# A change to a kernel

A Trainium2 kernel in raw Bass. Each change is traced through the code before it is run; then its result is given, and at the end why.

## The inputs

From the reference program:

~~~python
kernel_name = 'mk_flamingo_gated_d1_seqx_r2_1afa08'
~~~

The reference program's inputs, by name, type and shape:

~~~text
x: float32 [4, 2048, 512]
ctx_1024: float32 [4, 77, 512]
g_xattn: float32 [1]
g_ffn: float32 [1]
L0_xattn_ln_gamma: float32 [512]
L0_xattn_ln_beta: float32 [512]
L0_xattn_w_q: float32 [512, 1024]
L0_xattn_w_kv: float32 [512, 2048]
L0_xattn_w_out: float32 [1024, 512]
L0_xattn_b_out: float32 [512]
L0_xattn_gate: float32 [1]
L0_ffn_gate_w: float32 [10, 512]
L0_ffn_gate_b: float32 [10]
L0_ffn_expert_w: float32 [8, 512, 512]
L0_ffn_expert_b: float32 [8, 512]
~~~

## The kernel

This version passes the check below. Parts that the changes do not touch are left out, as marked.

~~~python
from contextlib import ExitStack
import concourse.bass as bass
from concourse import mybir
from concourse.alu_op_type import AluOpType as ALU
F32 = mybir.dt.float32
F16 = mybir.dt.float16
I32 = mybir.dt.int32
U32 = mybir.dt.uint32
ACT = mybir.ActivationFunctionType
AX_X = mybir.AxisListType.X
P = 128
D = 512
DT = D // P
HEADS = 16
DH = 64
INNER = HEADS * DH
PAIRS = INNER // P
BATCH = 4
SEQ = 2048
KEYS = 77
TOKENS = BATCH * SEQ
TILES = TOKENS // P
TPB = SEQ // P
COLS = HEADS * KEYS
KT = -(-COLS // P)
# ... lines 26 to 28 left out
BANK_HEADS = (6, 5, 5)
HEAD0 = (0, 6, 11)
PT_GROUPS = ((0, 4), (4, 8), (8, 10))
EPS = 1e-5
EXPERTS = 8
GATES = EXPERTS + 2
TOP_K = 2
# ... lines 36 to 39 left out
TABLE_ROWS = TABLE_TILES * P
# ... lines 41 to 53 left out
PRODUCTS = ((0, 0), (0, 1), (1, 0))
REGION = DT * 2 * COLS
# ... lines 56 to 58 left out
def load_u(engine, u_sb, u_dram, b, g):
# ... lines 60 to 62 left out
    yield engine.dma_start(u_sb[:, k0:whole], u[k0 * P:whole * P].rearrange("(k p) l n -> p k l n", p=P))
    if k1 == KT:
        first = (KT - 1) * P
        yield engine.dma_start(u_sb[0:LAST, KT - 1], u[first:COLS, 0:1].broadcast_to([LAST, 2, D]))
        yield engine.dma_start(u_sb[LAST:P, KT - 1, 0], u[first:first + ROOM, 1])
        yield engine.dma_start(u_sb[LAST:LAST_LO, KT - 1, 1], u[first + ROOM:COLS, 1])
class Rows:
    def __init__(self, stack, nc):
        def sb(name, shape, dt=F32):
            return stack.enter_context(nc.sbuf_tensor(name, shape, dt))
        def sem(name):
            return stack.enter_context(nc.semaphore(name))
# ... lines 75 to 84 left out
        self.z_parts = sb("z_parts", [P, 2, 2, D], F16)
        self.zT = sb("zT", [P, 2, 2, DT, P], F16)
        self.gate_parts = sb("gate_parts", [P, DT, 2, GATES], F16)
# ... lines 88 to 95 left out
        self.spread_ready = sem("spread_ready")
        self.rstd_ready = sem("rstd_ready")
        self.z_ready = sem("z_ready")
        self.affine_done = sem("affine_done")
# ... lines 100 to 108 stand in the diff
    MEASURED, NORMALIZED, SPLIT, TURNED, THIRD = 2, 5, 9, 13, 15
    C_SCALE, W16, V_SCALE = 16.0, 64.0, 16.0
    K_SCALE, WQ_SCALE = 2.0, M_SCALE * DH ** -0.5 / 2.0
    KV_CHUNKS, WQ_CHUNKS, WOUT_CHUNKS = 4, 2, 2
    PER_CHUNK = PAIRS // WOUT_CHUNKS
    PAIR_KEYS = 2 * KEYS
    TWOS = PAIRS // 2
    KD = KT // 2
    NU = BATCH * KD
    CK = BATCH * KEYS
    HALVES = (slice(0, DH), slice(DH, P))
    SEQ = [("ctx", n) for n in range(DT // 2)] + [("k", n) for n in range(TWOS)] + [("gates", 0)]
    SEQ += [("wq", n) for n in range(TWOS)]
    SEQ += [("v", n) for n in range(TWOS)] + [("m", n) for n in range(PAIRS)]
    for n in range(NU):
        SEQ += [("u", n)]
        SEQ += [("m", PAIRS + k) for k in range(n * (DT - 1) * PAIRS // NU, (n + 1) * (DT - 1) * PAIRS // NU)]
    AT = {job: n for n, job in enumerate(SEQ)}
    with ExitStack() as stack:
        def sb(name, shape, dt=F32):
            return stack.enter_context(nc.sbuf_tensor(name, shape, dt))
        def sem(name):
            return stack.enter_context(nc.semaphore(name))
        CHUNK = 2 * DT * D
# ... lines 133 to 135 left out
        def as_raw(chunk):
            return chunk.bitcast(F32).rearrange("p (t n) -> p t n", t=DT)
        def as_parts(chunk):
            return chunk.rearrange("p (l t n) -> p l t n", l=2, t=DT)
        k_parts = arena[:, 0:2 * PAIRS * CK].rearrange("p (l m c) -> p l m c", l=2, m=PAIRS)
# ... lines 141 to 144 left out
        ctxT = arena[:, at:at + 2 * DT * CK].rearrange("p (l t c) -> p l t c", l=2, t=DT)
        at = REGION // 2 + CHUNK
        fill = arena[:, at:at + 2 * FILL * 4].bitcast(F32).rearrange("p (r w) -> p r w", w=4)
        ones_row = arena[0:1, at + 2 * FILL * 4:at + 2 * FILL * 4 + KEYS]
        lent = u_sb[:].rearrange("p k l n -> p (k l n)")
        ctx_sb = lent[0:KEYS, 0:2 * BATCH * D].bitcast(F32).rearrange("p (b d) -> p b d", b=BATCH)
        raw_wout = lent[:, 0:2 * PAIRS * D].bitcast(F32).rearrange("p (m n) -> p m n", m=PAIRS)
        at = 2 * PAIRS * D
# ... lines 153 to 155 left out
        wout_parts = sb("wout_parts", [P, PAIRS, 2, D], F16)
        u_stage = sb("u_stage", [P, US, 2, 2, D], F16)
        wq_parts = sb("wq_parts", [P, 2, PAIRS, D], F16)
        bias_parts = sb("bias_parts", [1, 2, D], F16)
# ... lines 160 to 166 stand in the diff
        wq_in = [sem(f"wq_in{i}") for i in range(WQ_CHUNKS)]
        wout_in = [sem(f"wout_in{i}") for i in range(WOUT_CHUNKS)]
        small_in = sem("small_in")
        gate_rows_in = sem("gate_rows_in")
# ... lines 171 to 182 left out
        hi_ready = sem("hi_ready")
        lo_ready = sem("lo_ready")
# ... lines 185 to 192 left out
        def head_of(to, h):
            return to[:, :, h * KEYS:(h + 1) * KEYS]
        def job(what, n):
            bank = banks[AT[what, n] % NB]
            keys = bank[:, :, 0:CK]
# ... lines 198 to 202 left out
            if what == "gates":
                return [(row.gate_parts[:, :, 0, :], row.gate_parts[:, :, 1, :],
                         bank[:, 0, 0:DT * GATES].rearrange("p (t g) -> p t g", t=DT), G_SCALE)]
            if what == "wq":
                return [(wq_parts[:, 0, two], wq_parts[:, 1, two], bank[:], WQ_SCALE)]
            if what == "v":
                return [(head_of(v_block[half, 0], 4 * n + 2 * k + a), head_of(v_block[half, 1], 4 * n + 2 * k + a),
                         bank[half, k, 0:CK].rearrange("p (b j) -> p b j", b=BATCH), V_SCALE / (C_SCALE * W16))
                        for k in range(2) for a, half in enumerate(HALVES)]
            if what == "m":
                t, m = divmod(n, PAIRS)
                hi, lo = (m_all[:, :, t, part, m * PAIR_KEYS:(m + 1) * PAIR_KEYS].rearrange("p b (a j) -> p a b j", a=2)
# ... lines 215 to 217 left out
            to = u_sb[:, two] if q is None else u_stage[:, q % US]
            return [(to[:, :, 0], to[:, :, 1], bank[:], u_gain[:])]
        def u_pieces(n):
# ... lines 221 to 227 left out
            return [(stage[:, 0], u_sb[:, k]),
                    (stage[0:LAST, 1, 0:1].broadcast_to([LAST, 2, D]), u_sb[0:LAST, k + 1]),
                    (stage[0:ROOM, 1, 1], u_sb[LAST:P, k + 1, 0]),
                    (stage[ROOM:LAST, 1, 1], u_sb[LAST:LAST_LO, k + 1, 1])]
        def u_stores(slot, last):
            return 16 * sum(len(u_pieces(n)) for n in range(NU) if staged(n) in range(slot, last + 1, US))
        row.u_stores = [u_stores(s, NU) for s in range(US)]
        block = stack.enter_context(nc.Block())
        @block.sync
        def _(sp):
            def load_columns(to, src, c, signal):
                sp.dma_start(to, src[:, c * D:(c + 1) * D].rearrange("(t p) n -> p t n", p=P)).then_inc(signal, 16)
            sp.dma_start(ident[:], identity).then_inc(ident_in, 16)
# ... lines 241 to 245 left out
            sp.dma_start(gate_rows[:], gate_w).then_inc(gate_rows_in, 16)
# ... lines 247 to 251 left out
            sp.dma_start(gates[:, 2:3], g_ffn.rearrange("(a b) -> a b", a=1).broadcast_to([P, 1])).then_inc(small_in, 16)
            sp.dma_start(bias[:], b_out.rearrange("(a d) -> a d", a=1)).then_inc(small_in, 16)
            sp.wait_ge(product_ready, AT["ctx", DT // 2 - 1] + 1)
# ... lines 255 to 259 left out
            sp.dma_start(table.rearrange("(p c r) w -> p c (r w)", p=P, c=FILLS),
                         fill.rearrange("p r w -> p (r w)").unsqueeze(1).broadcast_to([P, FILLS, FILL * 4]),
                         ).then_inc(table_clear, 16)
            sp.dma_start(row.gamma[:], ln_gamma.rearrange("(a d) -> a d", a=1).broadcast_to([P, D])).then_inc(
                row.affine_in, 16)
            sp.dma_start(row.beta[:], ln_beta.rearrange("(a d) -> a d", a=1).broadcast_to([P, D])).then_inc(
                row.affine_in, 16)
            for i in range(2):
                sp.dma_start(row.x_ln[:, i, :], x_in[i * P:(i + 1) * P, :]).then_inc(row.x_ln_in[i], 16)
            for n in range(NU):
                if staged(n) is not None:
                    sp.wait_ge(hi_ready, AT["u", n] + 1)
                    sp.wait_ge(lo_ready, AT["u", n] + 1)
                if n == NORMALIZED:
                    for i in range(2):
# ... lines 275 to 284 stand in the diff
            sp.wait_ge(u_stored[0], u_stores(0, 0))
            sp.wait_ge(table_clear, 16)
        @block.tensor
        def _(pe):
            def bank(n):
                if n >= NB:
                    pe.wait_ge(hi_ready, n - NB + 1)
                    pe.wait_ge(lo_ready, n - NB + 1)
                return banks[n % NB]
            def turn_ctx(n, out):
                for t in range(2):
                    for b in range(BATCH):
                        last = pe.transpose(out[:, t, b * KEYS:(b + 1) * KEYS],
                                            ctx_sb[:, b, (2 * n + t) * P:(2 * n + t + 1) * P], ident[0:KEYS, 0:KEYS])
                return last
            def project(m, out):
                c, col = divmod(m * P, D)
                for h in range(2):
                    pe.wait_ge(kvw_hi_ready, 2 * c + h + 1)
                    pe.wait_ge(kvw_lo_ready, 2 * c + h + 1)
                    for k in range(2):
                        for t in range(2 * h, 2 * h + 2):
                            for wp, cp in PRODUCTS:
                                last = pe.matmul(out[:, k, 0:CK], kvw_parts[c][:, wp, t, col + k * P:col + (k + 1) * P],
                                                 ctxT[:, cp, t, :], start=(t == 0 and (wp, cp) == PRODUCTS[0]),
                                                 stop=(t == DT - 1 and (wp, cp) == PRODUCTS[-1]))
                return last
            def turn_gates(out):
                pe.wait_ge(gate_rows_in, 16)
                for t in range(DT):
                    last = pe.transpose(out[:, 0, t * GATES:(t + 1) * GATES], gate_rows[:, t * P:(t + 1) * P],
                                        ident[0:GATES, 0:GATES])
                return last
            def turn_wq(n, out):
                c, col = divmod(2 * n * P, D)
                pe.wait_ge(wq_in[c], 16)
                for k in range(2):
                    for t in range(DT):
                        last = pe.transpose(out[:, k, t * P:(t + 1) * P], raw_wq[c][:, t, col + k * P:col + (k + 1) * P],
                                            ident[:])
                return last
            def multiply_m(n, out):
                t, m = divmod(n, PAIRS)
                for wp, kp in PRODUCTS:
                    for a, half in enumerate(HALVES):
                        last = pe.matmul(out[:, a, 0:CK], wq_parts[half, wp, m, t * P:(t + 1) * P], k_parts[half, kp, m, :],
                                         start=((wp, kp) == PRODUCTS[0]), stop=((wp, kp) == PRODUCTS[-1]))
                return last
            def multiply_u(n, out):
# ... lines 334 to 337 left out
                for k in range(2 * j, 2 * j + 2):
# ... lines 339 to 343 left out
                    for m in range((keys - 1) // PAIR_KEYS, k * P // PAIR_KEYS - 1, -1):
                        mine = P if (m + 1) * PAIR_KEYS >= keys else (m + 1) * PAIR_KEYS - k * P
                        for vp, wp in PRODUCTS:
                            last = pe.matmul(out[0:mine, k - 2 * j, :], v_block[:, vp, b, k * P:k * P + mine],
                                             wout_parts[:, m, wp, :],
                                             start=((vp, wp) == PRODUCTS[0]), stop=((vp, wp) == PRODUCTS[-1]))
                            if k == 0 and (vp, wp) == PRODUCTS[0]:
# ... lines 351 to 356 stand in the diff
                out = bank(at)
                if what == "ctx":
                    last = turn_ctx(n, out)
                elif what == "k":
                    if n == 0:
                        pe.wait_ge(hi_ready, AT["ctx", DT // 2 - 1] + 1)
                        pe.wait_ge(lo_ready, AT["ctx", DT // 2 - 1] + 1)
# ... lines 364 to 368 left out
                elif what == "v":
                    last = project(PAIRS + 2 * n, out)
                elif what == "m":
                    if n < PAIRS:
                        pe.wait_ge(hi_ready, AT["wq", n // 2] + 1)
                        pe.wait_ge(lo_ready, AT["wq", n // 2] + 1)
                    last = multiply_m(n, out)
                else:
                    if n == 0:
                        pe.wait_ge(hi_ready, AT["v", TWOS - 1] + 1)
# ... lines 379 to 384 stand in the diff
        ORDER = [step for job_ in SEQ for step in [job_] + AFTER.get(job_, [])]
        @block.scalar
        def _(act):
            act.wait_ge(row.half_ready, 1)
            act.activation(tanh_half[:], row.minus_half[:], ACT.Tanh)
            for what, n in ORDER:
# ... lines 391 to 395 left out
                if what == "wout":
                    pairs = slice(n * PER_CHUNK, (n + 1) * PER_CHUNK)
                    act.wait_ge(wout_in[n], 16)
                    act.mul(wout_parts[:, pairs, 0, :], raw_wout[:, pairs], W16).then_inc(wout_hi_ready, 1)
# ... lines 400 to 409 left out
                if what == "u":
                    if n == 0:
                        act.wait_ge(gain_ready, 1)
                    if n == SPLIT:
                        for i in range(2):
                            act.wait_ge(row.affine_done, i + 1)
                            act.copy(row.z_parts[:, i, 0, :], row.z[:, i, :]).then_inc(row.z_hi_ready, 1)
# ... lines 417 to 419 left out
                act.wait_ge(product_ready, AT[what, n] + 1)
                for hi, lo, sums, scale in job(what, n):
                    last = act.activation(hi, sums, ACT.Copy, scale=scale)
                last.then_inc(hi_ready, 1)
        @block.vector
        def _(dve):
# ... lines 426 to 435 left out
            dve.memset(ones16[:], 1.0)
            dve.wait_ge(ident_in, 16)
            dve.tensor_copy(ident16[:], ident[:])
            for what, n in ORDER:
# ... lines 440 to 476 left out
                dve.wait_ge(hi_ready, AT[what, n] + 1)
# ... lines 478 to 482 left out
                last.then_inc(lo_ready, 1)
        @block.gpsimd
        def _(pool):
# ... lines 486 to 489 left out
            for c in range(WOUT_CHUNKS):
                pairs = slice(c * PER_CHUNK, (c + 1) * PER_CHUNK)
                pool.wait_ge(wout_hi_ready, c + 1)
                pool.tensor_scalar(raw_wout[:, pairs], raw_wout[:, pairs], W16, None, ALU.mult).then_inc(wout_scaled, 1)
                pool.wait_ge(wout_scaled, c + 1)
                pool.tensor_tensor(wout_parts[:, pairs, 1, :], raw_wout[:, pairs], wout_parts[:, pairs, 0, :],
# ... lines 496 to 500 left out
            for i in range(2):
                pool.wait_ge(row.z_hi_ready, i + 1)
                pool.tensor_tensor(row.z_parts[:, i, 1, :], row.z[:, i, :], row.z_parts[:, i, 0, :],
                                   ALU.subtract).then_inc(row.z_lo_ready, 1)
# ... lines 505 to 516 stand in the diff
        gamma, beta, x_ln, z, z_parts, zT = ln.gamma, ln.beta, ln.x_ln, ln.z, ln.z_parts, ln.zT
        stats, moments, spread, rstd, minus_half = ln.stats, ln.moments, ln.spread, ln.rstd, ln.minus_half
        gate_parts, ffn_gain = ln.gate_parts, ln.ffn_gain
        x_res = sb("x_res", [P, 2, D])
        top = sb("top", [P, 2, HEADS])
        less = sb("less", [P, 2, HEADS])
        minus_scale = sb("minus_scale", [P, BANK_HEADS[0]])
# ... lines 524 to 534 left out
        yT = sb("yT", [P, 2, 2, DT, P], F16)
# ... lines 536 to 557 left out
        row = sb("row", [P, GROUP * TOP_K])
# ... lines 559 to 561 left out
        tile_whole = sb("tile_whole", [P, GROUP * TOP_K], I32)
        tile_f = sb("tile_f", [P, GROUP * TOP_K])
        part_f = sb("part_f", [P, GROUP * TOP_K])
        kept = sb("kept", [P, GROUP, TOP_K])
# ... lines 566 to 574 stand in the diff
        totals = routing[:, RANK0 + GROUP * TOP_K * EXPERTS:RANK0 + (GROUP + 1) * TOP_K * EXPERTS]
        w_in = [sem(f"w_in{s}") for s in range(2)]
        w_hi_ready = sem("w_hi_ready")
        w_lo_ready = sem("w_lo_ready")
        u_in = [sem(f"u_in{g}") for g in range(len(PT_GROUPS))]
        x_ln_in, zT_in = ln.x_ln_in, ln.zT_in
        stats_ready, moments_ready, spread_ready, rstd_ready = (
            ln.stats_ready, ln.moments_ready, ln.spread_ready, ln.rstd_ready)
        z_ready, affine_done, z_hi_ready, z_lo_ready = ln.z_ready, ln.affine_done, ln.z_hi_ready, ln.z_lo_ready
# ... lines 584 to 590 stand in the diff
        pT_hi_in = [sem(f"pT_hi_in{s}") for s in range(2)]
        pT_lo_in = [sem(f"pT_lo_in{s}") for s in range(2)]
        inverse_ready = sem("inverse_ready")
        p_ready = sem("p_ready")
# ... lines 595 to 627 left out
        def live(i):
            return not isinstance(i, int) or 0 <= i < TILES
        def later(i, n):
            return not isinstance(i, int) or i >= n
        def live_group(g):
            return not isinstance(g, int) or 0 <= g < GROUPS
        def run(engine, step, tail):
            first, last = 3 * GROUP, TILES - GROUP
            for i in range(first):
                step(i, i % 2, i // GROUP, i % GROUP)
            with engine.Fori(0, (last - first) // GROUP) as r:
                for k in range(GROUP):
                    step(GROUP * r + first + k, k % 2, r + first // GROUP, k)
# ... lines 641 to 646 left out
        def side(g):
            return 1 if isinstance(g, int) and g == GROUPS - 2 else 0
        def landed(i, s):
            return 8 * (i - s) + 16
        def w_half(i, s, part):
            at = part * D + s * (D // 2)
            return w_parts[:, bass.ds(i // 2, 1), at:at + D // 2].rearrange("p a n -> p (a n)")
        def rows(tensor, i):
            return tensor[bass.ds(i * P, P), :]
        block = stack.enter_context(nc.Block())
        @block.sync
        def _(sp):
            def load_x_ln(i, s):
                sp.dma_start(x_ln[:, s, :], rows(x_in, i)).then_inc(x_ln_in[s], 16)
            def load_x_res(i, s):
                sp.dma_start(x_res[:, s, :], rows(x_in, i)).then_inc(x_res_in[s], 16)
            def load_w(i, s):
                if later(i, 2):
                    sp.wait_ge(w_lo_ready, i - 1)
                w_rows = expert_w.rearrange("e (t p) (h n) -> (e t) h p n", p=P, h=2)
                sp.dma_start(w_raw[:, s, :], w_rows[bass.ds(i // 2, 1), s].rearrange("a p n -> (a p) n")).then_inc(
                    w_in[s], 16)
            def turn_z(i, s):
                sp.wait_ge(z_hi_ready, i + 1)
                sp.nop(nofuse=True)
                sp.wait_ge(z_lo_ready, i + 1)
                sp.nop(nofuse=True)
                if later(i, 2):
                    sp.wait_ge(scores_ready, 3 * (i - 1))
                    sp.nop(nofuse=True)
                sp.dma_start_transpose(out=zT[:, s].rearrange("p l t q -> p (l t) q"),
                                       in_=z_parts[:, s].rearrange("p l d -> p (l d)")).then_inc(zT_in[s], 16)
# ... lines 679 to 697 left out
                sp.nop(nofuse=True)
                sp.dma_start_transpose(out=pT[:, s, 1], in_=p_parts[:, 1]).then_inc(pT_lo_in[s], 16)
            def store(i, s):
                sp.wait_ge(x_out_ready, i + 1)
# ... lines 702 to 708 stand in the diff
                if live(i - 2):
                    if later(i, 4):
                        sp.wait_ge(x_out_ready, i - 3)
                    load_x_res(i - 2, s)
# ... lines 713 to 724 left out
            def batch(b, first=False, last=False):
                i0 = b * TPB
                step(i0, 0)
                if first:
                    for u_stored, stores in zip(ln.u_stored, ln.u_stores):
# ... lines 730 to 732 left out
                if first:
                    for i in range(2, 6):
                        step(i, i % 2)
                else:
                    for g in range(len(PT_GROUPS)):
                        sp.wait_ge(u_read, 3 * i0 + g - 2)
                        sp.nop(nofuse=True)
                        for load in load_u(sp, u_sb, u_dram, b, g):
                            load.then_inc(u_in[g], 16)
                with sp.Fori(2 if first else 0, TPB // 2 - 3) as q:
# ... lines 743 to 747 left out
            batch(0, first=True)
# ... lines 749 to 754 left out
            sp.dma_start(expert_bias[:], expert_b.rearrange("(a e) d -> a e d", a=1).broadcast_to(
                [P, EXPERTS, D])).then_inc(bias_in, 16)
# ... lines 757 to 759 left out
        def _(pe):
            def score(i, s, banks):
                if 0 in banks:
                    pe.wait_ge(zT_in[s], landed(i, s))
                for k in banks:
                    if later(i, 2):
                        pe.wait_ge(exp_ready, 3 * (i - 2) + k + 1)
                    n, c0 = BANK_HEADS[k] * KEYS, HEAD0[k] * KEYS
                    for t in range(DT):
                        for zp, mp in PRODUCTS:
                            m = m_all[:, bass.ds(i // TPB, 1), t, mp, c0:c0 + n].rearrange("p a c -> p (a c)")
                            last = pe.matmul(scores[s][k][:, 0:n], zT[:, s, zp, t, :], m,
                                             start=(t == 0 and (zp, mp) == PRODUCTS[0]),
                                             stop=(t == DT - 1 and (zp, mp) == PRODUCTS[-1]))
                    last.then_inc(scores_ready, 1)
            def mix_values(i, s):
# ... lines 776 to 778 left out
                for g, (k0, k1) in enumerate(PT_GROUPS):
                    if later(i, TPB):
                        pe.wait_ge(u_in[g], (64 if k1 == KT else 16) * (i // TPB))
                    for k in range(k0, min(k1, KT - 1)):
                        for pp, up in PRODUCTS:
                            last = pe.matmul(mix[:], pT[:, s, pp, k, :], u_sb[:, k, up, :],
                                             start=(k == 0 and (pp, up) == PRODUCTS[0]), stop=False)
                    if k1 == KT:
                        for part, n in ((0, P), (1, LAST_LO)):
                            last = pe.matmul(mix[:], pT[0:n, s, part, KT - 1, :], u_sb[0:n, KT - 1, part, :],
# ... lines 789 to 792 left out
            def turn_last(i, s):
                pe.wait_ge(y_ready, i + 1)
                pe.wait_ge(exp_ready, 3 * TILES)
                for t in range(DT):
                    last = pe.transpose(turned[:, t, :], y[:, s, t * P:(t + 1) * P], ident[:])
                last.then_inc(y_turned, 1)
            def gate(i, s, q, turn):
                if isinstance(i, int) and i == TILES - 1:
# ... lines 801 to 808 left out
                bank = gate_bank[:, turn].rearrange("p l g -> p (l g)")
                for t in range(DT):
                    pe.matmul(bank, yT[:, s, 0, t, :], gate_parts[:, t].rearrange("p l g -> p (l g)"), start=(t == 0),
                              stop=False)
                    last = pe.matmul(bank[:, 0:GATES], yT[:, s, 1, t, :], gate_parts[:, t, 0, :], start=False,
                                     stop=(t == DT - 1))
                last.then_inc(gate_summed, 1)
            def rank(g):
# ... lines 817 to 821 left out
                pe.matmul(rank_bank, ones16[:], placed[:].unsqueeze(1).broadcast_to([P, GROUP, TOP_K * EXPERTS]),
                          start=False, stop=False)
                for t in range(GROUP - 1):
                    last = pe.matmul(rank_bank[:, t + 1:], ones16[:], onehot[:, t:t + 1].broadcast_to(
# ... lines 826 to 837 stand in the diff
                    gate(i - 4, s, q, turn)
            def tail(i, s, turn):
                if live(i - 2):
                    mix_values(i - 2, s)
# ... lines 842 to 848 left out
                if i == TILES + GROUP - 1:
                    rank(GROUPS - 1)
                    pe.wait_ge(placed_ready, GROUPS + 1)
                    pe.matmul(totals, ones16[:], placed[:], start=True, stop=True).then_inc(counted, 1)
            run(pe, step, tail)
        @block.scalar
        def _(act):
            def split_z(i, s):
                act.wait_ge(affine_done, i + 1)
                if later(i, 2):
                    act.wait_ge(zT_in[s], landed(i - 2, s))
                    act.nop(nofuse=True)
                act.copy(z_parts[:, s, 0, :], z[:, s, :]).then_inc(z_hi_ready, 1)
            def exponent(i, s, k):
# ... lines 863 to 865 left out
                for h in range(HEAD0[k], HEAD0[k] + BANK_HEADS[k]):
                    at = (h - HEAD0[k]) * KEYS
                    last = act.activation(expd[:, s, h * KEYS:(h + 1) * KEYS], scores[s][k][:, at:at + KEYS], ACT.Exp,
# ... lines 869 to 890 left out
                act.activation(w_half(i, s, 0), w_raw[:, s, :], ACT.Copy, scale=W_SCALE).then_inc(w_hi_ready, 1)
            def exponent_gap(g):
                act.wait_ge(gap_ready, g + 1)
                act.activation(ratio[:], gap[:], ACT.Exp).then_inc(ratio_ready, 1)
# ... lines 895 to 903 stand in the diff
                if live(i - 3):
                    split_y(i - 3, 1 - s)
                if live(i):
                    exponent(i, s, 2)
# ... lines 908 to 924 left out
            act.wait_ge(bias_in, 16)
            act.mul(expert_bias[:], expert_bias[:], W_SCALE)
        @block.vector
        def _(dve):
# ... lines 929 to 936 left out
            def normalize(i, s):
                if later(i, 2):
                    dve.wait_ge(z_lo_ready, i - 1)
# ... lines 940 to 946 left out
            def less_top(i, s, k):
                h0, nh = HEAD0[k], BANK_HEADS[k]
                bank = scores[s][k][:, 0:nh * KEYS].rearrange("p (h j) -> p h j", h=nh)
                dve.wait_ge(scores_ready, 3 * i + k + 1)
                dve.tensor_reduce(top[:, s, h0:h0 + nh], bank, AX_X, ALU.max).then_inc(top_ready, 1)
# ... lines 952 to 954 left out
            def probabilities(i, s):
# ... lines 956 to 959 left out
                dve.scalar_tensor_tensor(e, e, P_SCALE, inverse[:, s].unsqueeze(2).broadcast_to([P, HEADS, KEYS]),
# ... lines 961 to 1075 left out
            def place_3(g):
                if later(g, 1) and side(g) == 0:
                    dve.wait_ge(listing.scattered[0], 16 * GROUP * TOP_K * (g - side(g - 1)))
# ... lines 1079 to 1101 left out
            def place_6(g):
                after(g, 11)
                dve.tensor_tensor(placed[:], placed[:], hot_sum[:], ALU.add).then_inc(placed_ready, 1)
# ... lines 1105 to 1263 left out
            dve.memset(placed[:], 0.0).then_inc(placed_ready, 1)
# ... lines 1265 to 1268 left out
            listing.find_tiles(dve, 0).then_inc(listing.listed, 1)
        @block.gpsimd
        def _(pool):
# ... lines 1272 to 1274 left out
            def z_low(i, s):
                pool.wait_ge(z_hi_ready, i + 1)
                pool.tensor_tensor(z_parts[:, s, 1, :], z[:, s, :], z_parts[:, s, 0, :], ALU.subtract).then_inc(
# ... lines 1278 to 1338 left out
class Listing:
    def __init__(self, stack, nc):
        def sb(name, shape, dt=F32):
            return stack.enter_context(nc.sbuf_tensor(name, shape, dt))
# ... lines 1343 to 1358 left out
        self.scattered = [stack.enter_context(nc.semaphore(f"scattered{n}")) for n in range(3)]
        self.done = stack.enter_context(nc.semaphore("list_done"))
        self.listed = stack.enter_context(nc.semaphore("listed"))
        self.steps = 0
    def scatter(self, pool, table, side, t, k, signal):
        pool.indirect_dma_start(table, bass.IndirectOffsetOnAxis(
# ... lines 1365 to 1374 left out
        last, n = self.tiles_f, 1
        for to in self.ends:
# ... lines 1377 to 1396 left out
class Choice:
    def __init__(self, stack, nc, k, x_got, sum_got, yT_banks, out_banks):
        def sem(name):
            return stack.enter_context(nc.semaphore(f"{name}_{k}"))
        def sb(name, shape, dt):
            return stack.enter_context(nc.sbuf_tensor(f"{name}_{k}", shape, dt))
# ... lines 1403 to 1406 left out
        self.yT_bank, self.out_bank = yT_banks, out_banks
# ... lines 1408 to 1410 left out
        self.y_hi_ready = sem("y_hi_ready")
        self.y_lo_ready = sem("y_lo_ready")
        self.yT_summed = sem("yT_summed")
        self.expert_summed = sem("expert_summed")
# ... lines 1415 to 1421 stand in the diff
    TURNS = 3
    with ExitStack() as stack:
        def sb(name, shape, dt=F32):
            return stack.enter_context(nc.sbuf_tensor(name, shape, dt))
        y = sb("expert_y", [P, TURNS, D], F32)
        biased = sb("biased", [P, TURNS, D], F32)
# ... lines 1428 to 1435 stand in the diff
        early_x = sb("early_x", [P, EARLY, 1], I32)
        early_sum = sb("early_sum", [P, EARLY, 1], I32)
        early_ready = stack.enter_context(nc.semaphore("early_ready"))
        early_sum_in = [stack.enter_context(nc.semaphore(f"early_sum_in{s}")) for s in range(EARLY)]
# ... lines 1440 to 1446 stand in the diff
        FIRST = 2
        def entries(k, r):
            if k == 0:
                return entry_in[0], 16 * (FIRST + R * r)
# ... lines 1451 to 1454 left out
        def later(j, n):
            return not isinstance(j, int) or j >= n
        def first_pass(r):
            return isinstance(r, int) and r == 0
        def buffer(s):
            return s % R % TURNS
# ... lines 1461 to 1481 left out
        block = stack.enter_context(nc.Block())
        @block.sync
        def _(sp):
            spots = table.rearrange("(p t) w -> p t w", p=P)
            def fetch(k, r, places, signals):
                for s, (place, signal) in enumerate(zip(places, signals)):
                    sp.dma_start(slots[:, k, r * R + s, :],
                                 spots[:, bass.ds(place, 1), :].rearrange("p a w -> p (a w)")).then_inc(signal, 16)
            def places(k, r):
                row = listing.tile_at[0:1, k, r * R:(r + 1) * R]
                return nc.values_load_multi_w_load_instructions(row, (sp.engine,), min_val=0, max_val=TABLE_TILES - 1,
                                                                skip_runtime_bounds_check_because="find_tiles clamps it")[1]
            sp.wait_ge(listing.listed, 1)
            first = places(0, 0)
            sp.wait_ge(listing.scattered[0], 16 * TOP_K * (TILES - 2 * GROUP))
            sp.wait_ge(listing.scattered[1], 16 * 2 * GROUP)
            fetch(0, 0, first, FIRST * entry_in[0:1] + (R - FIRST) * entry_in[1:2])
            for r in range(1, PASSES):
                sp.wait_ge(entry_in[0], 16 * (FIRST + R * (r - 1)))
                fetch(0, r, places(0, r), R * entry_in[0:1])
                if r == 1:
                    sp.wait_ge(listing.listed, 2)
                    sp.wait_ge(listing.scattered[2], 16 * 2 * GROUP)
# ... lines 1505 to 1511 left out
        def _(pool):
            def gather(signal, to, source, rows):
                pool.indirect_dma_start(to, None, source, bass.IndirectOffsetOnAxis(ap=rows, axis=0),
                                        bounds_check=source.shape[0] - 1, oob_is_err=False).then_inc(signal, 16)
# ... lines 1516 to 1541 left out
            for c in choices:
                def step(r, s, live, _):
                    if live(LEAD) and not (c.k == 0 and first_pass(r) and s + LEAD < LEAD):
                        _, place, j = at(r, s, LEAD)
                        gathers(c, place, j)
                    if live(-1):
                        _, place, j = at(r, s, -1)
# ... lines 1549 to 1558 left out
        def _(pe):
# ... lines 1560 to 1584 left out
            for c in choices:
# ... lines 1586 to 1590 left out
                if c.k == 1:
                    pe.wait_ge(listing.listed, 2)
                tiles = run(pe, c, step, 1, uses_experts=True)
        @block.scalar
        def _(act):
            def high_y(c, j, s):
# ... lines 1597 to 1599 left out
                act.copy(yT[:, s, 0], c.yT_bank[s][:]).then_inc(c.y_hi_ready, 1)
# ... lines 1601 to 1608 left out
            def clear(ring, n):
                act.activation(ring, ones16[:, 0:1].broadcast_to([P, n]), ACT.Copy, scale=0.0).then_inc(cleared, 1)
# ... lines 1611 to 1625 left out
        def _(dve):
# ... lines 1627 to 1638 left out
            def low_y(c, j, s):
# ... lines 1640 to 1642 left out
                dve.tensor_tensor(yT[:, s, 1], c.yT_bank[s][:], yT[:, s, 0], ALU.subtract).then_inc(c.y_lo_ready, 1)
            def weigh_bias(c, r, s, j, e):
# ... lines 1645 to 1650 left out
                dve.scalar_tensor_tensor(biased[:, buffer(s), :],
                                         expert_bias[:, bass.ds(e, 1), :].rearrange("p a n -> p (a n)"), own[:, 1:2],
                                         c.sum_got[:, s, :], ALU.mult, ALU.add).then_inc(c.biased_ready, 1)
            def name_out(c, r, s, j, first_tiles):
# ... lines 1655 to 1660 left out
                own = slots[:, c.k, bass.ds(j, 1), 0:1].rearrange("p a b -> p (a b)")
# ... lines 1662 to 1666 left out
            def finish(c, r, s, j):
                own = slots[:, c.k, bass.ds(j, 1), 1:2].rearrange("p a b -> p (a b)")
# ... lines 1669 to 1671 left out
                dve.scalar_tensor_tensor(result[:, s, :], c.out_bank[buffer(s)][:], own, biased[:, buffer(s), :],
# ... lines 1673 to 1677 left out
            listing.find_tiles(dve, 1).then_inc(listing.listed, 1)
# ... lines 1679 to 1700 left out
def flamingo_block(nc, x, ctx_1024, g_xattn, g_ffn, L0_xattn_ln_gamma, L0_xattn_ln_beta, L0_xattn_w_q,
                   L0_xattn_w_kv, L0_xattn_w_out, L0_xattn_b_out, L0_xattn_gate, L0_ffn_gate_w, L0_ffn_gate_b,
                   L0_ffn_expert_w, L0_ffn_expert_b, identity, out):
    x_in = x.rearrange("b s d -> (b s) d")
    x_final = out.rearrange("b s d -> (b s) d")
    u_dram = nc.dram_tensor("u_dram", [BATCH, COLS, 2, D], F16, kind="Internal").ap()
    comb = nc.dram_tensor("comb", [TOKENS, 2 * D], F32, kind="Internal").ap()
    table = nc.dram_tensor("table", [TABLE_ROWS, 4], F32, kind="Internal").ap()
    with ExitStack() as stack:
        ident = stack.enter_context(nc.sbuf_tensor("ident", [P, P], F32))
        ident16 = stack.enter_context(nc.sbuf_tensor("ident16", [P, P], F16))
        ones16 = stack.enter_context(nc.sbuf_tensor("ones16", [P, P], F16))
        placed = stack.enter_context(nc.sbuf_tensor("placed", [P, TOP_K * EXPERTS], F16))
        arena = stack.enter_context(nc.sbuf_tensor("arena", [P, REGIONS * REGION], F16))
        m_all = arena[:, REGION:].rearrange("p (b t l c) -> p b t l c", b=BATCH, t=DT, l=2)
# ... lines 1716 to 1735 stand in the diff
def kernel(**inputs):
    import numpy as _np
    import concourse.bacc as _bacc
    from concourse import mybir as _mybir
# ... lines 1740 to 1744 left out
    for name, a in given:
        arrays[f"in_{name}_dram"] = a
        args.append(nc.dram_tensor(f"in_{name}_dram", a.shape, _mybir.dt.from_np(a.dtype), kind="ExternalInput").ap())
# ... lines 1748 to 1751 left out
~~~

## The check

Each version is built for the chip and then run in the instruction-level simulator with its race detector on. The run must end, and the outputs must be finite and agree with the reference within bounds. A version can fail by a data race, a semaphore race, a deadlock, NaN or inf, wrong values, a read of memory that it has not written, or a refusal by the build. The simulator fills memory that was never written with NaN and refuses most reads of bytes that still belong to an earlier tile.

## Change 1, to the kernel above

~~~diff
--- before.py
+++ after.py
@@ -100,9 +100,11 @@
         self.z_hi_ready = sem("z_hi_ready")
         self.z_lo_ready = sem("z_lo_ready")
         self.zT_in = [sem(f"zT_in{s}") for s in range(2)]
+        self.scores_ready = sem("scores_ready")
 def fold_context(nc, ident, identity, ident16, ones16, wq, wkv, wout, b_out, gate, g_xattn, ctx, arena, m_all, u_dram,
-                 u_sb, table, x_in, ln_gamma, ln_beta, gate_w, g_ffn, row):
+                 u_sb, table, x_in, ln_gamma, ln_beta, gate_w, g_ffn, row, pairs):
     NB = 4
+    SCORE_PAIR = 3
     US = FOLD_SLOTS
     FILL = 66
     FILLS = TABLE_TILES // FILL
@@ -160,7 +162,7 @@
         gates, tanhs = row.gates, row.tanhs
         u_gain = sb("u_gain", [P, 1])
         tanh_half = sb("tanh_half", [P, 1])
-        banks = [stack.enter_context(nc.psum_tensor(f"fold{i}", [P, 2, 512], F32)) for i in range(NB)]
+        banks = pairs
         ident_in = sem("ident_in")
         ctx_in = sem("ctx_in")
         kv_in = [sem(f"kv_in{i}") for i in range(KV_CHUNKS)]
@@ -275,10 +277,12 @@
                         sp.wait_ge(row.z_ready, i + 1)
                         sp.dma_start(row.x_ln[:, i, :], x_in[(i + 2) * P:(i + 3) * P, :]).then_inc(row.x_ln_in[i], 16)
                 if n == TURNED:
-                    sp.wait_ge(row.z_hi_ready, 1)
-                    sp.wait_ge(row.z_lo_ready, 1)
-                    sp.dma_start_transpose(out=row.zT[:, 0].rearrange("p l t q -> p (l t) q"),
-                                           in_=row.z_parts[:, 0].rearrange("p l d -> p (l d)")).then_inc(row.zT_in[0], 16)
+                    for i in range(2):
+                        sp.wait_ge(row.z_hi_ready, i + 1)
+                        sp.wait_ge(row.z_lo_ready, i + 1)
+                        sp.dma_start_transpose(out=row.zT[:, i].rearrange("p l t q -> p (l t) q"),
+                                               in_=row.z_parts[:, i].rearrange("p l d -> p (l d)")).then_inc(
+                                                   row.zT_in[i], 16)
                 if staged(n) is not None:
                     for piece, to in u_pieces(n):
                         sp.dma_start(to, piece).then_inc(u_stored[staged(n) % US], 16)
@@ -351,6 +355,18 @@
                                 for part in range(2):
                                     pe.matmul(out[0:KEYS, 0, :], ones_row, bias_parts[:, part], start=False, stop=False)
                 return last
+            def first_scores(k):
+                pair = -(-(HEAD0[k] + BANK_HEADS[k]) // 2)
+                need = max(AT["m", (DT - 1) * PAIRS + pair - 1] + 1, len(SEQ) - (len(SEQ) - 1 - SCORE_PAIR) % NB)
+                pe.wait_ge(hi_ready, need)
+                pe.wait_ge(lo_ready, need)
+                n, c0 = BANK_HEADS[k] * KEYS, HEAD0[k] * KEYS
+                for t in range(DT):
+                    for zp, mp in PRODUCTS:
+                        last = pe.matmul(banks[SCORE_PAIR][:, k, 0:n], row.zT[:, 0, zp, t, :], m_all[:, 0, t, mp, c0:c0 + n],
+                                         start=(t == 0 and (zp, mp) == PRODUCTS[0]),
+                                         stop=(t == DT - 1 and (zp, mp) == PRODUCTS[-1]))
+                last.then_inc(row.scores_ready, 1)
             pe.wait_ge(ident_in, 16)
             pe.wait_ge(ctx_in, 16)
             for at, (what, n) in enumerate(SEQ):
@@ -379,6 +395,9 @@
                         pe.wait_ge(lo_ready, AT["v", TWOS - 1] + 1)
                     last = multiply_u(n, out)
                 last.then_inc(product_ready, 1)
+            pe.wait_ge(row.zT_in[0], 16)
+            for k in range(2):
+                first_scores(k)
         AFTER = {("ctx", DT // 2 - 1): [("kvw", 0), ("kvw", 1), ("kvw", 2), ("kvw", 3)], ("k", 2): [("kvw", 4), ("kvw", 5)],
                  ("wq", 1): [("kvw", 6), ("kvw", 7)], ("wq", 3): [("wout", 0)], ("v", 0): [("gains", 0)],
                  ("v", 1): [("wout", 1)]}
@@ -505,12 +524,10 @@
             pool.wait_ge(row.spread_ready, 3)
             pool.tensor_tensor(row.rstd[:, 0], row.spread[:, 0], row.minus_half[:], ALU.pow).then_inc(row.rstd_ready, 1)
 def attend(nc, ident, ident16, x_in, u_dram, m_all, u_sb, comb, gate_b,
-           ln, table, placed, ones16, expert_w, w_parts, listing, expert_b, expert_bias, bias_in):
+           ln, table, placed, ones16, expert_w, w_parts, listing, expert_b, expert_bias, bias_in, banks):
     with ExitStack() as stack:
         def sb(name, shape, dt=F32):
             return stack.enter_context(nc.sbuf_tensor(name, shape, dt))
-        def psum(name, shape, dt=F32):
-            return stack.enter_context(nc.psum_tensor(name, shape, dt))
         def sem(name):
             return stack.enter_context(nc.semaphore(name))
         w_raw = sb("w_raw", [P, 2, D // 2])
@@ -566,9 +583,8 @@
         kept_sum = sb("kept_sum", [P, GROUP])
         kept_div = sb("kept_div", [P, GROUP])
         kept_inv = sb("kept_inv", [P, GROUP])
-        scores = [[psum(f"scores{s}_{k}", [P, 512]) for k in range(3)] for s in range(2)]
-        mix = psum("mix", [P, D])
-        routing = psum("routing", [P, 512])
+        scores = [[banks[6], banks[7], banks[0]], banks[1:4]]
+        mix, routing = banks[4:6]
         gate_bank = routing[:, 0:RANK0].rearrange("p (t l g) -> p t l g", t=GROUP, l=2)
         turned = scores[0][0][:].rearrange("p (t q) -> p t q", t=DT)
         rank_bank = routing[:, RANK0:RANK0 + GROUP * TOP_K * EXPERTS].rearrange("p (t e) -> p t e", t=GROUP)
@@ -584,7 +600,7 @@
         x_res_in = [sem(f"x_res_in{s}") for s in range(2)]
         stored = [sem(f"stored{s}") for s in range(2)]
         const_ready = sem("const_ready")
-        scores_ready = sem("scores_ready")
+        scores_ready = ln.scores_ready
         top_ready = sem("top_ready")
         less_ready = sem("less_ready")
         exp_ready = sem("exp_ready")
@@ -702,7 +718,7 @@
                 sp.dma_start(rows(comb, i).rearrange("q (l d) -> q l d", l=2),
                              x_out[:, s, :].unsqueeze(1).broadcast_to([P, 2, D])).then_inc(stored[s], 16)
             def step(i, s):
-                if live(i + 1):
+                if live(i + 1) and not (isinstance(i, int) and i == 0):
                     turn_z(i + 1, 1 - s)
                 if live(i - 4) and not (isinstance(i, int) and i - 4 == TILES - 1):
                     turn_y(i - 4, s)
@@ -826,12 +842,13 @@
                         [P, GROUP - 1 - t, TOP_K * EXPERTS]), start=False, stop=(t == GROUP - 2))
                 last.then_inc(rank_summed, 1)
             def step(i, s, q, turn):
-                if live(i):
+                first = isinstance(i, int) and i == 0
+                if live(i) and not first:
                     score(i, s, (0,))
                 if turn == 2 and live_group(q - 2):
                     rank(q - 2)
                 if live(i):
-                    score(i, s, (1, 2))
+                    score(i, s, (2,) if first else (1, 2))
                 if live(i - 2):
                     mix_values(i - 2, s)
                 if live(i - 4):
@@ -895,9 +912,12 @@
             def step(i, s, q, turn):
                 if live(i - 1):
                     split_p(i - 1, 1 - s)
+                first = isinstance(i, int) and i == 0
+                if first:
+                    split_z(i + 2, s)
                 if live(i):
                     exponent(i, s, 0)
-                if live(i + 2):
+                if live(i + 2) and not first:
                     split_z(i + 2, s)
                 if live(i):
                     exponent(i, s, 1)
@@ -1415,7 +1435,7 @@
         self.biased_ready = sem("biased_ready")
         self.result_ready = sem("result_ready")
         self.put = [sem(f"put{s}") for s in range(RING)]
-def run_experts(nc, ident, ones16, w_parts, slots, expert_bias, bias_in, got_rings, comb, x_final, table, listing):
+def run_experts(nc, ident, ones16, w_parts, slots, expert_bias, bias_in, got_rings, comb, x_final, table, listing, banks):
     R = RING
     EARLY = 4
     LEAD = 4
@@ -1428,8 +1448,8 @@
         result = sb("result", [P, R, D], F32)
         yT = sb("expert_yT", [P, TURNS, 2, DT, P], F16)
         w_of = w_parts.rearrange("p (e t) x -> p e t x", t=DT)
-        yT_banks = [stack.enter_context(nc.psum_tensor(f"yT_bank{s}", [P, DT, P], F32)) for s in range(TURNS)]
-        out_banks = [stack.enter_context(nc.psum_tensor(f"out_bank{s}", [P, D], F32)) for s in range(TURNS)]
+        yT_banks = [bank.rearrange("p (t q) -> p t q", t=DT) for bank in banks[0:TURNS]]
+        out_banks = banks[TURNS:2 * TURNS]
         one_ring, two_ring = got_rings
         choices = [Choice(stack, nc, 0, one_ring, one_ring, yT_banks, out_banks),
                    Choice(stack, nc, 1, two_ring[:, :, 0], two_ring[:, :, 1], yT_banks, out_banks)]
@@ -1440,7 +1460,7 @@
         halves = comb.rearrange("n (l d) -> (n l) d", l=2)
         tile_expert, inner_passes = listing.tile_expert, listing.inner_passes
         cleared = stack.enter_context(nc.semaphore("cleared"))
-        spare_bank = stack.enter_context(nc.psum_tensor("spare_bank", [P, D], F32))
+        spare_bank = banks[2 * TURNS]
         warmed = stack.enter_context(nc.semaphore("warmed"))
         WARM = 14
         entry_in = [stack.enter_context(nc.semaphore(f"entry_in{n}")) for n in range(2)]
@@ -1716,20 +1736,22 @@
         w_parts = arena[:, 0:EXPERTS * DT * W_STEP].rearrange("p (e x) -> p e x", x=W_STEP)
         u_sb = stack.enter_context(nc.sbuf_tensor("u_sb", [P, KT, 2, D], F16))
         row = Rows(stack, nc)
+        pairs = [stack.enter_context(nc.psum_tensor(f"banks{n}", [P, 2, 512], F32)) for n in range(4)]
+        banks = [pair[:, n, :] for pair in pairs for n in range(2)]
         fold_context(nc, ident, identity, ident16, ones16, L0_xattn_w_q, L0_xattn_w_kv, L0_xattn_w_out, L0_xattn_b_out, L0_xattn_gate,
                      g_xattn, ctx_1024, arena, m_all, u_dram, u_sb, table,
-                     x_in, L0_xattn_ln_gamma, L0_xattn_ln_beta, L0_ffn_gate_w, g_ffn, row)
+                     x_in, L0_xattn_ln_gamma, L0_xattn_ln_beta, L0_ffn_gate_w, g_ffn, row, pairs)
         listing = Listing(stack, nc)
         bias_in = stack.enter_context(nc.semaphore("bias_in"))
         expert_bias = u_sb[:].rearrange("p k l n -> p (k l n)")[:, 0:2 * EXPERTS * D].bitcast(F32).rearrange(
             "p (e n) -> p e n", e=EXPERTS)
         attend(nc, ident, ident16, x_in, u_dram, m_all, u_sb, comb,
                L0_ffn_gate_b, row, table, placed, ones16, L0_ffn_expert_w, w_parts, listing, L0_ffn_expert_b, expert_bias,
-               bias_in)
+               bias_in, banks)
         slots = stack.enter_context(nc.sbuf_tensor("slots", [P, TOP_K, LIST, 4], F32))
         got_rings = [stack.enter_context(nc.sbuf_tensor("one_ring", [P, RING, D], F32)),
                      stack.enter_context(nc.sbuf_tensor("two_ring", [P, RING, 2, D], F32))]
-        run_experts(nc, ident, ones16, w_parts, slots, expert_bias, bias_in, got_rings, comb, x_final, table, listing)
+        run_experts(nc, ident, ones16, w_parts, slots, expert_bias, bias_in, got_rings, comb, x_final, table, listing, banks)
 _INS = ['x', 'ctx_1024', 'g_xattn', 'g_ffn', 'L0_xattn_ln_gamma', 'L0_xattn_ln_beta', 'L0_xattn_w_q',
         'L0_xattn_w_kv', 'L0_xattn_w_out', 'L0_xattn_b_out', 'L0_xattn_gate', 'L0_ffn_gate_w', 'L0_ffn_gate_b',
         'L0_ffn_expert_w', 'L0_ffn_expert_b']
~~~

### Trace

1. The hunks, in order.
- `Rows`: `scores_ready` becomes a semaphore shared by `fold_context` and `attend`.
- `fold_context`: takes `pairs`, `SCORE_PAIR = 3`, `banks = pairs`.
- Fold SP at `n == TURNED`: transposes slots 0 and 1 of `z_parts` into `zT`, one increment each on `zT_in[i]`.
- Fold PE: `first_scores(k)`, k = 0, 1, writes `pairs[3][:, k]`, reads `zT[:, 0]` and `m_all[:, 0]`, increments `scores_ready`.
- `attend`: `scores = [[b6, b7, b0], [b1, b2, b3]]`, `mix` = b4, `routing` = b5.
- Attend SP: step 0 drops `turn_z(1, 1)`.
- Attend PE: step 0 scores only k = 2.
- Attend ACT: step 0 runs `split_z(2, 0)` before `exponent(0, 0, 0)`.
- `run_experts`: b0-b2, b3-b5, b6 replace its PSUM tensors.
- Top level: four `[P, 2, 512]` tensors, sliced into eight banks.

2. PSUM space and mapping. Four pairs of 2 × 2 KiB give 16 KiB per partition, all eight banks. The printed PSUM allocations of the three functions are all replaced. `banks[6]` and `banks[7]` are `pairs[3][:, 0]` and `pairs[3][:, 1]`, so `first_scores(0)` and `first_scores(1)` fill exactly `scores[0][0]` and `scores[0][1]`. Widths are 6·77 = 462 and 5·77 = 385 fp32, each inside one bank.

3. SEQ positions. TWOS = 4, KT = ⌈1232/128⌉ = 10, KD = 5, NU = 20. ctx sits at 0-1, k at 2-5, gates 6, wq 7-10, v 11-14, m0-m7 at 15-22. Then come 20 u jobs and 24 m jobs, so len(SEQ) = 67. After u(n) come m(8+k) for k in [⌊24n/20⌋, ⌊24(n+1)/20⌋). AT[u, n] = 23 + n + ⌊1.2n⌋. So u15 = 56, m26 = 57, u16 = 58, m27 = 59, u17 = 60, m28 = 61, u18 = 62, m29 = 63, u19 = 64, m30 = 65, m31 = 66.

4. Is pair 3 free when `first_scores` overwrites it? Jobs with index ≡ 3 mod 4 use it, the last being 63. The second term of `need` is 67 − (63 mod 4) = 64. `hi_ready` and `lo_ready` rise once per job, so 64 means job 63 has been read out by both ACT and DVE. Jobs 64-66 are drained from pairs 0, 1, 2, which are different banks. No collision arises.

5. Is `m_all` written where it is read? For k = 0, pair = 3, columns 0..461, three pairs of 154. The latest needed job is m(24+2) = m26 at 57, giving 58, and need = 64. For k = 1, pair = ⌈11/2⌉ = 6, columns 462..846, inside six pairs (924). The job is m29 at 63, so need = 64. An m job writes all batches for one (t, m), and jobs with t < 3 come earlier in the count. m30 and m31, still in flight, write columns from 924 upward, outside the read. Each group opens with `start` on its own bank.

6. The second fold transpose. It reads `z_parts[:, 1]` behind `z_hi_ready ≥ 2` and `z_lo_ready ≥ 2`. ACT gives both hi increments at `n == SPLIT` (u9), and Pool gives both lo increments in its `for i in range(2)` loop. Does either depend on SP passing TURNED (13)? ACT's copies need `affine_done`, reached before u9. Pool's loop needs only `z_hi_ready` among printed lines, and SP already needed the first increment at this spot. PE's new wait `zT_in[0] ≥ 16` comes after all jobs, and its SP producer waits only on `hi_ready`/`lo_ready` of u13 and earlier stores. No cycle forms.

7. Two transposes in flight. The Trainium skill, "DMA: Bandwidth & Descriptors", says corruption comes from two different streams, and the transposes issued from SP form one stream. Both here come from SP, on separate semaphores, into separate slots.

8. Is the transpose of slot 1 finished before anything touches its bytes? SP's printed fold tail waits only `u_stored[0]` and `table_clear`, not `zT_in[1]`. The same skill page warns that completion is not FIFO per issuing engine, so each later access should follow a wait on `zT_in[1]`, directly or through another engine. `score(1, 1)` has 0 in its banks and waits `zT_in[1] ≥ landed(1, 1) = 16`. The overwrite of `z_parts[:, 1, 0]` is `split_z(3, 1)`, which waits `landed(1, 1) = 16`. `z_low(3, 1)` follows `z_hi_ready ≥ 4`, hence that wait as well. The next increment comes from `turn_z(3, 1)`, which waits `z_hi_ready ≥ 4`, so 16 can only mean the fold transpose.

9. The waits dropped from attend PE step 0. `score(0, 0, (0,))` carried `zT_in[0] ≥ 16`. `score(0, 0, (2,))` still reads `zT[:, 0]`, and PE itself waited on that value at the end of the fold. It writes b0, last used by job 64 (u19), and reads `m_all` columns 847..1231, written up to m31. No printed wait in `score` covers those. They depend on the fold block ending before the attend block starts, which the code needs everywhere attend reads `m_all` or reuses PSUM. The block-exit code is not printed. Since b0 is used in both blocks, this is the riskiest point.

10. `scores_ready` counts. The fold gives 1 and 2, attend's k = 2 gives 3, and tile 1 gives 4-6. `less_top(0, 0, k)` waits 1, 2, 3, and `turn_z(2, 0)` waits 3·(2−1) = 3, so `zT[:, 0]` is rewritten only after all of tile 0's scores. All increments come from matmuls on PE. The Trainium skill, "TensorE: Matmul & The Clock Gate", says matmuls complete in program order. The semaphore outlives both blocks because `Rows` owns it. For tile 2, `score(2, 0, k)` waits `exp_ready ≥ k + 1` before reusing b6, b7, b0. At the last tile, `turned` in b6 waits `exp_ready ≥ 3·TILES`.

11. The dropped `turn_z(1, 1)`. Its waits were `z_hi_ready ≥ 2` and `z_lo_ready ≥ 2`; `later(1, 2)` is false. The fold now makes both on SP. `zT_in[1]` totals stay the same: 16 for tile 1, 32 = landed(3, 1) for tile 3. `batch(b)` with an integer `i0 ≠ 0` keeps its `turn_z`, and so does a register `i0`.

12. ACT reorder. `split_z(2, 0)` now waits `affine_done ≥ 3` and `zT_in[0] ≥ 16` before any exponent. A deadlock would need the producer of the third `affine_done` to depend on `exp_ready ≥ 1`. The fold already loads `x_ln` tiles 2 and 3 and computes an `rstd` after `spread_ready ≥ 3`, so tile 2's statistics are ready early. `normalize(2, 0)` shows only `z_lo_ready ≥ 1`. The DVE and Pool step orders of attend are left out. No printed line ties `affine_done` to an exponent. The `z_hi_ready` sequence is unchanged: this is increment 3.

13. `run_experts`. `yT_banks` become rearranged views of shape [P, 4, 128], `out_banks` [P, 512], `spare_bank` b6. Seven distinct banks are used. Printed uses are `c.yT_bank[s][:]` and `c.out_bank[...][:]`, both plain slicing of an access pattern. The matmuls there are left out, so their start flags cannot be checked; physical reuse of banks across phases existed before the change.

14. Weighing. No printed line shows a certain fault. The riskiest new access is the early matmul into pair 3, closed by `pe.wait_ge(hi_ready, need)` and `pe.wait_ge(lo_ready, need)` with need = 64. Next is the fold transpose of slot 1, closed by the `zT_in[1]` waits in `score` and `split_z`. Two possible faults remain in unprinted code: a race on b0 across the block boundary, and a cycle from the ACT reorder. The forecast is that the version passes.

Verdict before the run: it passes the check (chance of passing: 77 in 100).

### Result

The version passed the check. It also gave the right result on a Trainium2 chip.

## Why change 1 passed

A near version read memory that it had not written, or went out of bounds:

~~~text
RuntimeError: Attempt to read data for psum tensor scores0_0 (id: 11) accessed memory that's potentially conflicting with
  - fold3 (line 165, 
~~~

From that version to this one (the hunks that bear on the fault; 3 others are left out):

~~~diff
--- before.py
+++ after.py
@@ -103,5 +103,5 @@
         self.scores_ready = sem("scores_ready")
 def fold_context(nc, ident, identity, ident16, ones16, wq, wkv, wout, b_out, gate, g_xattn, ctx, arena, m_all, u_dram,
-                 u_sb, table, x_in, ln_gamma, ln_beta, gate_w, g_ffn, row):
+                 u_sb, table, x_in, ln_gamma, ln_beta, gate_w, g_ffn, row, pairs):
     NB = 4
     SCORE_PAIR = 3
@@ -163,5 +163,5 @@
         u_gain = sb("u_gain", [P, 1])
         tanh_half = sb("tanh_half", [P, 1])
-        banks = [stack.enter_context(nc.psum_tensor(f"fold{i}", [P, 2, 512], F32)) for i in range(NB)]
+        banks = pairs
         ident_in = sem("ident_in")
         ctx_in = sem("ctx_in")
@@ -525,10 +525,8 @@
             pool.tensor_tensor(row.rstd[:, 0], row.spread[:, 0], row.minus_half[:], ALU.pow).then_inc(row.rstd_ready, 1)
 def attend(nc, ident, ident16, x_in, u_dram, m_all, u_sb, comb, gate_b,
-           ln, table, placed, ones16, expert_w, w_parts, listing, expert_b, expert_bias, bias_in):
+           ln, table, placed, ones16, expert_w, w_parts, listing, expert_b, expert_bias, bias_in, banks):
     with ExitStack() as stack:
         def sb(name, shape, dt=F32):
             return stack.enter_context(nc.sbuf_tensor(name, shape, dt))
-        def psum(name, shape, dt=F32):
-            return stack.enter_context(nc.psum_tensor(name, shape, dt))
         def sem(name):
             return stack.enter_context(nc.semaphore(name))
@@ -586,8 +584,6 @@
         kept_div = sb("kept_div", [P, GROUP])
         kept_inv = sb("kept_inv", [P, GROUP])
-        scores = [[None, None, psum("scores0_2", [P, 512])], [psum(f"scores1_{k}", [P, 512]) for k in range(3)]]
-        mix = psum("mix", [P, D])
-        routing = psum("routing", [P, 512])
-        scores[0][0:2] = [psum(f"scores0_{k}", [P, 512]) for k in range(2)]
+        scores = [[banks[6], banks[7], banks[0]], banks[1:4]]
+        mix, routing = banks[4:6]
         gate_bank = routing[:, 0:RANK0].rearrange("p (t l g) -> p t l g", t=GROUP, l=2)
         turned = scores[0][0][:].rearrange("p (t q) -> p t q", t=DT)
@@ -1741,7 +1737,9 @@
         u_sb = stack.enter_context(nc.sbuf_tensor("u_sb", [P, KT, 2, D], F16))
         row = Rows(stack, nc)
+        pairs = [stack.enter_context(nc.psum_tensor(f"banks{n}", [P, 2, 512], F32)) for n in range(4)]
+        banks = [pair[:, n, :] for pair in pairs for n in range(2)]
         fold_context(nc, ident, identity, ident16, ones16, L0_xattn_w_q, L0_xattn_w_kv, L0_xattn_w_out, L0_xattn_b_out, L0_xattn_gate,
                      g_xattn, ctx_1024, arena, m_all, u_dram, u_sb, table,
-                     x_in, L0_xattn_ln_gamma, L0_xattn_ln_beta, L0_ffn_gate_w, g_ffn, row)
+                     x_in, L0_xattn_ln_gamma, L0_xattn_ln_beta, L0_ffn_gate_w, g_ffn, row, pairs)
         listing = Listing(stack, nc)
         bias_in = stack.enter_context(nc.semaphore("bias_in"))
@@ -1750,9 +1748,9 @@
         attend(nc, ident, ident16, x_in, u_dram, m_all, u_sb, comb,
                L0_ffn_gate_b, row, table, placed, ones16, L0_ffn_expert_w, w_parts, listing, L0_ffn_expert_b, expert_bias,
-               bias_in)
+               bias_in, banks)
         slots = stack.enter_context(nc.sbuf_tensor("slots", [P, TOP_K, LIST, 4], F32))
         got_rings = [stack.enter_context(nc.sbuf_tensor("one_ring", [P, RING, D], F32)),
                      stack.enter_context(nc.sbuf_tensor("two_ring", [P, RING, 2, D], F32))]
-        run_experts(nc, ident, ones16, w_parts, slots, expert_bias, bias_in, got_rings, comb, x_final, table, listing)
+        run_experts(nc, ident, ones16, w_parts, slots, expert_bias, bias_in, got_rings, comb, x_final, table, listing, banks)
 _INS = ['x', 'ctx_1024', 'g_xattn', 'g_ffn', 'L0_xattn_ln_gamma', 'L0_xattn_ln_beta', 'L0_xattn_w_q',
         'L0_xattn_w_kv', 'L0_xattn_w_out', 'L0_xattn_b_out', 'L0_xattn_gate', 'L0_ffn_gate_w', 'L0_ffn_gate_b',
~~~

The fragile place is the hand-over of tile 0's first two score banks from `fold_context` to `attend`. `first_scores` writes `banks[SCORE_PAIR][:, k, 0:n]`, and `less_top` and `exponent` read `scores[0][0]` and `scores[0][1]` with no rewrite between, because step 0 runs only `score(i, s, (2,) ...)`.

The deciding rule is the checker's: most reads of bytes that still belong to an earlier tensor are refused, this one among them, as the message shows. The near version wrote through `fold3`, then allocated `psum(f"scores0_{k}", [P, 512])` last so that it landed on the same banks. The bytes held the scores but belonged to `fold3`, and the read of `scores0_0` was refused; the first reader is likely the `tensor_reduce` in `less_top`. The original kernel also allocated `fold{i}` and `scores{s}_{k}` separately, but there `score(0, 0, ...)` wrote all three banks under their own names before any read.

Here `pairs` is allocated once in `flamingo_block`, `banks = pairs` in the fold, and `scores = [[banks[6], banks[7], banks[0]], banks[1:4]]` makes `banks[6]` and `banks[7]` views of `pairs[3]`. Writer and reader name one live tensor. The overwrite of pair 3 is ordered by `need` = 64, covering job 63. The near version on a chip: not run.

The trace in hindsight. Step 2 decided it by mapping `banks[6]` and `banks[7]` to `pairs[3][:, 0]` and `pairs[3][:, 1]`, with steps 4 and 5 (need = 64, recounted). It did not state that the single shared tensor is what makes the read legal, and step 14 ranked the early matmul into pair 3 as riskiest for its ordering, not for the tensor that its reader names. One clause of step 6 is false as written: the SP producer of `zT_in[0]` does not wait "only" on `hi_ready`/`lo_ready`, since the printed lines also make SP wait for `z_ready` at `NORMALIZED` and for `z_hi_ready` and `z_lo_ready` at `TURNED`. The run shows that no cycle follows from these waits. Steps 12 and 13 rested on left-out lines: the DVE and Pool step orders, the expert matmuls; step 9 rested on the block exit, whose code is not printed. Step 6 also leaned on unprinted fold lines for `affine_done`. The simulator reported no race on `banks[0]` across the block boundary and no cycle from the ACT reorder; the chip run gave the right result.

To carry over. When work is hoisted into an earlier phase and its PSUM result is read in a later one, check that writer and reader use views of one tensor allocated outside both phases, not two allocations that land on the same bank.
